# A change to a kernel

A Trainium2 kernel in Tile for eight cores. Each change is traced through the code before it is run; then its result is given, and at the end why.

## The inputs

From the reference program:

~~~python
kernel_name = 'mk_decoder_postln_d1_seqx_r4_97d4a1'
~~~

The reference program's inputs, by name, type and shape, before any split over the cores:

~~~text
x: bfloat16 [32, 128, 1024]
ctx_4096: bfloat16 [32, 128, 1024]
L0_attn_wq: bfloat16 [1024, 1024]
L0_attn_wk: bfloat16 [256, 1024]
L0_attn_wv: bfloat16 [256, 1024]
L0_attn_wo: bfloat16 [1024, 1024]
L0_xattn_weight: bfloat16 [128, 128, 3]
L0_ffn_A: bfloat16 [8, 16, 1024]
L0_ffn_B: bfloat16 [8, 1024, 16]
L0_ffn_Wr: bfloat16 [8, 1024]
L0_ffn_br: bfloat16 [8]
~~~

## The kernel

This version passes the check below.

~~~python
import math
import ml_dtypes
import numpy as np
from concourse import bass, mybir
from concourse.libnrt import PhysicalAddress, logical_to_physical_core_id
from concourse.kernels.custom_comms.operand import get_peer_info
B8 = ("core_a", "core_b", "hbm")
BF = mybir.dt.bfloat16
F32 = mybir.dt.float32
I32 = mybir.dt.int32
ACT = mybir.ActivationFunctionType
ALU = mybir.AluOpType
AX = mybir.AxisListType
ENG = mybir.EngineType
NB = 4
D = 1024
LN_EPS = 1e-5
COS_EPS = 1e-8
SCALE = 1.0 / math.sqrt(32.0)
HUGE = 3e38
SAFE = 1e30
def input_shard_spec():
    return {"x": (B8, None, None), "ctx_4096": (B8, None, None)}
def phys_of(logical):
    return PhysicalAddress.from_phys(logical_to_physical_core_id(logical))
def host_tables():
    ident = np.eye(128, dtype=np.float32)
    rot = np.zeros((128, 128), np.float32)
    for h in range(4):
        for d in range(16):
            rot[h * 32 + d, h * 32 + d + 16] = -1.0
            rot[h * 32 + d + 16, h * 32 + d] = 1.0
    up = np.arange(128)[None, :] >= np.arange(128)[:, None]
    mask_kq = np.where(up, HUGE, 0.0).astype(np.float32)
    mask_qk = np.where(up.T, HUGE, -HUGE).astype(np.float32)
    onehot = np.zeros((128, 64), np.float32)
    onehot[:, 31] = 1.0
    ones = np.ones((128, 128), np.float32)
    bf = np.concatenate([ident, rot.T, rot, mask_kq, mask_qk, ones, onehot], axis=1)
    inv = 1.0 / 10000.0 ** (np.arange(0, 32, 2, dtype=np.float32) / 32)
    fr = np.arange(128, dtype=np.float32)[:, None] * inv[None, :]
    emb = np.concatenate([fr, fr], axis=-1).T
    cs = np.concatenate([np.tile(np.cos(emb), (4, 1)), np.tile(np.sin(emb), (4, 1))], axis=1)
    return np.ascontiguousarray(bf.astype(ml_dtypes.bfloat16)), np.ascontiguousarray(cs.astype(np.float32))
def kernel(tc, ins, outs):
    nc = tc.nc
    x, ctx = ins["x"], ins["ctx_4096"]
    wq, wk, wv, wo = (ins["L0_attn_w" + s] for s in "qkvo")
    xw = ins["L0_xattn_weight"]
    fA, fB, fW, fb = (ins["L0_ffn_" + s] for s in ("A", "B", "Wr", "br"))
    out = outs[0]
    nc.scalar.preload_act_table_set("natural_log_exp_and_others")
    bf_np, cs_np = host_tables()
    bf_dram = nc.inline_tensor(bf_np, name="tab_bf")
    cs_dram = nc.inline_tensor(cs_np, name="tab_cs")
    with (
        tc.sbuf_pool(name="keep", bufs=1) as keep,
        tc.sbuf_pool(name="work", bufs=1) as work,
        tc.sbuf_pool(name="tiny", bufs=4) as tiny,
        tc.tile_pool(name="dram", bufs=1, space=bass.MemoryType.DRAM) as dram,
        tc.psum_pool(name="ps", bufs=1) as ps,
    ):
        def small(name):
            return ps.tile([128, 512], F32, tag="y", bufs=4, name=name)
        def smallb(name):
            return ps.tile([128, 8, 128], BF, tag="y", bufs=4, name=name)
        gath = dram.tile([NB, 7, 128, D], BF, name="gath")
        wr16 = dram.tile([16, D], BF, name="wr16")
        rnd = dram.tile([NB * D + 1], F32, name="rnd")
        simd = dram.tile([2, NB * D + 4], BF, name="simd")
        x_sb = keep.tile([128, NB, D], BF, name="x_sb")
        xT = keep.tile([128, 8, 512], BF, name="xT")
        wkT = keep.tile([128, 8, 256], BF, name="wkT")
        wvT = keep.tile([128, 8, 256], BF, name="wvT")
        wqT = keep.tile([128, 8, 2, 4, 128], BF, name="wqT")
        woT = keep.tile([128, 2, 4, D], BF, name="woT")
        wqN = [keep.tile([128, 8, 512], BF, name=f"wqN{c}") for c in range(2)]
        kT = keep.tile([128, 2, 2, 512], BF, name="kT")
        V = keep.tile([128, NB, 256], BF, name="V")
        t1 = keep.tile([128, 2, 4, 512], BF, name="t1")
        t2 = keep.tile([128, 2, 4, 512], BF, name="t2")
        attnT = keep.tile([128, 2, 4, 512], BF, name="attnT")
        S = keep.tile([128, 3, NB, D], BF, name="S")
        AT = keep.tile([128, 8, 144], BF, name="AT")
        Bt = keep.tile([128, 128, 8], BF, name="Bt")
        Wc = keep.tile([128, 3, 128], BF, name="Wc")
        brow = keep.tile([1, 8], BF, name="brow")
        tb = keep.tile([128, 832], BF, name="tb")
        cs = keep.tile([128, 256], F32, name="cs")
        epsln = keep.tile([128, 1], F32, name="epsln")
        acc = keep.tile([128, NB, 8], F32, name="acc")
        flag = keep.tile([1, NB], I32, name="flag")
        x1 = [keep.tile([128, D], BF, name=f"x1_{b}") for b in range(NB)]
        x2 = [keep.tile([128, D], BF, name=f"x2_{b}") for b in range(NB)]
        ot = [keep.tile([128, D], BF, name=f"ot_{b}") for b in range(NB)]
        loT = [keep.tile([128, 128], BF, name=f"loT_{b}") for b in range(NB)]
        ident, rotT, rot, mask_kq, mask_qk, ones = (tb[:, i * 128:(i + 1) * 128] for i in range(6))
        onehot = tb[:, 768:832]
        cosb = cs[:, 0:128].unsqueeze(1).to_broadcast([128, 4, 128])
        sinb = cs[:, 128:256].unsqueeze(1).to_broadcast([128, 4, 128])
        def v4(ap):
            return ap.rearrange("p (b s) -> p b s", b=4)
        def bsl(b):
            return slice(b * 128, (b + 1) * 128)
        nc.scalar.dma_start(out=cs[:], in_=cs_dram[:, :])
        nc.sync.dma_start(out=tb[:], in_=bf_dram[:, :])
        for b in range(NB):
            nc.sync.dma_start(out=x_sb[:, b, :], in_=x[b, :, :])
        for c in range(2):
            nc.sync.dma_start_transpose(wkT[:, :, bsl(c)], wk[bsl(c), :])
        def load_wq(c):
            for r in range(4):
                nc.sync.dma_start_transpose(wqN[c][:, :, bsl(r)], wq[bsl(c * 4 + r), :])
        load_wq(0)
        for c in range(2):
            nc.sync.dma_start_transpose(wvT[:, :, bsl(c)], wv[bsl(c), :])
        e = [work.tile([128, D], BF, tag="g", bufs=7, name=f"cx{b}") for b in range(NB)]
        for b in range(NB):
            nc.sync.dma_start(out=e[b][:], in_=ctx[b, :, :])
        load_wq(1)
        for t in range(8):
            nc.sync.dma_start_transpose(woT[:, :, :, bsl(t)].rearrange("p c r o -> p (c r) o"), wo[bsl(t), :])
        xwn = work.tile([128, 128, 3], BF, name="xwn")
        nc.sync.dma_start(out=xwn[:], in_=xw[:, :, :])
        nc.sync.dma_start(out=brow[:], in_=fb[:].unsqueeze(0))
        for i in range(2):
            nc.sync.dma_start(out=wr16[i * 8:(i + 1) * 8, :], in_=fW[:, :])
        bn = work.tile([128, 8, 8, 16], BF, name="bn")
        nc.sync.dma_start(out=bn[:].rearrange("p h o r -> p h (o r)"),
                          in_=fB[:, :, :].rearrange("h (p o) r -> p h (o r)", o=8))
        nc.sync.dma_start_transpose(AT[:, :, 0:128], fA[:, :, :].rearrange("h r d -> (h r) d"))
        nc.sync.dma_start_transpose(AT[:, :, 128:144], wr16[:, :])
        nc.vector.memset(epsln[:], LN_EPS)
        for b in range(NB):
            p = smallb("xp")
            for i in range(8):
                nc.tensor.transpose(p[:, i, :], x_sb[:, b, bsl(i)], ident)
            (nc.scalar.copy if b % 2 else nc.vector.tensor_copy)(xT[:, :, bsl(b)], p[:])
        kps = []
        for c in range(2):
            p = small("kp")
            for i in range(8):
                nc.tensor.matmul(p[:], wkT[:, i, bsl(c)], xT[:, i, :], start=(i == 0), stop=(i == 7))
            kc = work.tile([128, 512], BF, tag="kc", bufs=2, name="kc")
            ks = work.tile([128, 512], BF, tag="ks", bufs=2, name="ks")
            nc.vector.tensor_mul(v4(kc[:]), v4(p[:]), cosb)
            nc.vector.tensor_mul(v4(ks[:]), v4(p[:]), sinb)
            kps.append((kc, ks))
        for c in range(2):
            kc, ks = kps[c]
            p1, p2 = small("k1"), small("k2")
            nc.tensor.matmul(p1[:], ident, kc[:], start=True, stop=False)
            nc.tensor.matmul(p1[:], rotT, ks[:], start=False, stop=True)
            nc.scalar.copy(kT[:, 0, c, :], p1[:])
            nc.tensor.matmul(p2[:], rot, kc[:], start=True, stop=False)
            nc.tensor.matmul(p2[:], ident, ks[:], start=False, stop=True)
            nc.scalar.copy(kT[:, 1, c, :], p2[:])
        def v_proj():
            for b in range(NB):
                p = small("vp")
                for i in range(8):
                    nc.tensor.matmul(p[:, 0:256], xT[:, i, bsl(b)], wvT[:, i, :], start=(i == 0), stop=(i == 7))
                nc.scalar.copy(V[:, b, :], p[:, 0:256])
        def q_proj(c, g):
            p = small("qp")
            for i in range(8):
                nc.tensor.matmul(p[:], wqT[:, i, c, g, :], xT[:, i, :], start=(i == 0), stop=(i == 7))
            nc.vector.tensor_mul(v4(t1[:, c, g, :]), v4(p[:]), cosb)
            nc.vector.tensor_mul(v4(t2[:, c, g, :]), v4(p[:]), sinb)
        def q_perm(c):
            for r in range(4):
                nc.vector.tensor_copy(wqT[:, :, c, :, r * 32:(r + 1) * 32],
                                      wqN[c][:, :, bsl(r)].rearrange("p i (g d) -> p i g d", g=4))
        q_perm(0)
        for g in range(4):
            q_proj(0, g)
        v_proj()
        def attention(c, b):
            bs = bsl(b)
            for h in range(2):
                sc = ps.tile([128, 2, 512], F32, tag="sc", name="sc")
                for v, t in ((0, t1), (1, t2)):
                    for j in range(2):
                        r = h * 2 + j
                        rs = slice(r * 32, (r + 1) * 32)
                        nc.tensor.matmul(sc[:, j, :].rearrange("p (g q) -> p g q", g=4),
                                         kT[rs, v, c, bs], t[rs, c, :, bs], start=(v == 0), stop=(v == 1))
                P = work.tile([128, 2, 4, 128], BF, tag="P", bufs=4, name="P")
                Pv = P[:].rearrange("p r g q -> p (r g) q")
                nc.scalar.activation(P[:].rearrange("p r g q -> p r (g q)"), sc[:], ACT.Exp, scale=SCALE,
                                     accum_out=acc[:, b, c * 4 + h:c * 4 + h + 1])
                nc.gpsimd.affine_select(out=Pv, in_=Pv, pattern=[[0, 8], [1, 128]], compare_op=ALU.is_ge,
                                        fill=0.0, base=0, channel_multiplier=-1)
                ol = ps.tile([128, 2, 2, 128], F32, tag="ol", bufs=2, name="ol")
                for u in range(2):
                    for j in range(2):
                        hv = (c * 4 + h * 2 + j) * 32
                        lhs = ones[:, 0:32] if u else V[:, b, hv:hv + 32]
                        for g in range(4):
                            nc.tensor.matmul(ol[g * 32:(g + 1) * 32, u, j, :], lhs, P[:, j, g, :],
                                             start=True, stop=True)
                lr = work.tile([128, 2, 128], F32, tag="lr", bufs=2, name="lr")
                nc.scalar.activation(lr[:], ol[:, 1], ACT.Ln)
                rr = work.tile([128, 2, 128], F32, tag="rr", bufs=2, name="rr")
                nc.scalar.activation(rr[:], lr[:], ACT.Exp, scale=-1.0, accum_out=acc[:, b, c * 4 + 2 + h:c * 4 + 3 + h])
                nc.vector.tensor_mul(attnT[:, c, h * 2:h * 2 + 2, bs], ol[:, 0], rr[:])
        def attention_true_max(c, b):
            bs = bsl(b)
            ol = small("olm")
            for r in range(4):
                rs = slice(r * 32, (r + 1) * 32)
                hv = (c * 4 + r) * 32
                s = small("sm")
                for g in range(4):
                    for v, t in ((0, t1), (1, t2)):
                        nc.tensor.matmul(s[:, bsl(g)], t[rs, c, g, bs], kT[rs, v, c, bs], start=(v == 0), stop=(v == 1))
                sm = work.tile([128, 4, 128], F32, tag="sm", name="sm")
                nc.vector.tensor_tensor(sm[:], v4(s[:]), mask_qk.unsqueeze(1).to_broadcast([128, 4, 128]), ALU.min)
                m = tiny.tile([128, 4], F32, tag="m", name="m")
                nc.vector.tensor_reduce(m[:], sm[:], axis=AX.X, op=ALU.max)
                nm = tiny.tile([128, 4], F32, tag="nmx", name="nmx")
                nc.vector.tensor_scalar(nm[:], m[:], -SCALE, None, ALU.mult)
                pm = work.tile([128, 4, 128], BF, tag="P", bufs=4, name="pm")
                z = tiny.tile([128, 4], F32, tag="zx", name="zx")
                for g in range(4):
                    nc.scalar.activation(pm[:, g, :], sm[:, g, :], ACT.Exp, bias=nm[:, g:g + 1], scale=SCALE,
                                         accum_out=z[:, g:g + 1])
                rz = tiny.tile([128, 4], F32, tag="rzx", name="rzx")
                nc.vector.reciprocal(rz[:], z[:])
                nc.vector.tensor_mul(pm[:], pm[:], rz[:].unsqueeze(2).to_broadcast([128, 4, 128]))
                pt = smallb("pt")
                for g in range(4):
                    nc.tensor.transpose(pt[:, g, :], pm[:, g, :], ident)
                pts = work.tile([128, 512], BF, tag="ks", bufs=2, name="pts")
                nc.vector.tensor_copy(v4(pts[:]), pt[:, 0:4, :])
                for g in range(4):
                    nc.tensor.matmul(ol[g * 32:(g + 1) * 32, bsl(r)], V[:, b, hv:hv + 32], pts[:, bsl(g)],
                                     start=True, stop=True)
            nc.vector.tensor_copy(attnT[:, c, :, bs], v4(ol[:]))
        def layernorm(y, dst):
            st = tiny.tile([128, 2, 6], F32, tag="st", name="st")
            for h in range(2):
                nc.vector.bn_stats(st[:, h, :], y[h][:])
            mv = tiny.tile([128, 2], F32, tag="mv", name="mv")
            nc.vector.bn_aggr(mv[:], st[:])
            lv = tiny.tile([128, 1], F32, tag="lv", name="lv")
            nc.scalar.activation(lv[:], mv[:, 1:2], ACT.Ln, bias=epsln[:])
            rs = tiny.tile([128, 1], F32, tag="rs", name="rs")
            nc.scalar.activation(rs[:], lv[:], ACT.Exp, scale=-0.5)
            nb = tiny.tile([128, 1], F32, tag="nb", name="nb")
            nc.vector.tensor_scalar(dst[:, 0:512], y[0][:], mv[:, 0:1], rs[:], ALU.subtract, ALU.mult)
            nc.gpsimd.tensor_scalar(nb[:], mv[:, 0:1], rs[:], -1.0, ALU.mult, ALU.mult)
            nc.scalar.activation(dst[:, 512:1024], y[1][:], ACT.Identity, bias=nb[:], scale=rs[:])
        def stage_a(b):
            y = [small("y1a"), small("y1b")]
            for h in range(2):
                hs = slice(h * 512, (h + 1) * 512)
                nc.tensor.matmul(y[h][:], ident, x_sb[:, b, hs], start=True, stop=False)
                for i in range(8):
                    nc.tensor.matmul(y[h][:], attnT[:, i // 4, i % 4, bsl(b)], woT[:, i // 4, i % 4, hs],
                                     start=False, stop=(i == 7))
            layernorm(y, x1[b])
        def stage_b(b):
            g = [work.tile([128, D], BF, tag="g", bufs=7, name=f"g{k}") for k in range(3)]
            for k in (1, 0, 2):
                nc.vector.tensor_mul(g[k][:], x1[b][:], S[:, k, b, :])
            y = [small("y2a"), small("y2b")]
            for h in range(2):
                hs = slice(h * 512, (h + 1) * 512)
                nc.tensor.matmul(y[h][:], ident, x1[b][:, hs], start=True, stop=False)
                nc.tensor.matmul(y[h][:], Wc[:, 1, :], g[1][:, hs], start=False, stop=False)
                a0 = 1 if h == 0 else 0
                nc.tensor.matmul(y[h][:, a0:512], Wc[:, 0, :], g[0][:, h * 512 + a0 - 1:h * 512 + 511],
                                 start=False, stop=False)
                a1 = 512 if h == 0 else 511
                nc.tensor.matmul(y[h][:, 0:a1], Wc[:, 2, :], g[2][:, h * 512 + 1:h * 512 + 1 + a1],
                                 start=False, stop=True)
            layernorm(y, x2[b])
        def stage_c1(b):
            p = smallb("x2p")
            for i in range(8):
                nc.tensor.transpose(p[:, i, :], x2[b][:, bsl(i)], ident)
            x2T = work.tile([128, D], BF, tag="g", bufs=7, name="x2T")
            nc.vector.tensor_copy(x2T[:].rearrange("p (i s) -> p i s", i=8), p[:])
            f = small("f1")
            for i in range(8):
                nc.tensor.matmul(f[:, 0:136], x2T[:, bsl(i)], AT[:, i, 0:136], start=(i == 0), stop=False)
            nc.tensor.matmul(f[:, 128:136], ones[0:1, :], brow[:], start=False, stop=True)
            nm = tiny.tile([128, 1], F32, tag="nm", name="nm")
            nc.vector.tensor_reduce(nm[:], f[:, 128:136], axis=AX.X, op=ALU.max, negate=True)
            ex = tiny.tile([128, 8], F32, tag="ex", name="ex")
            z = tiny.tile([128, 1], F32, tag="z", name="z")
            nc.scalar.activation(ex[:], f[:, 128:136], ACT.Exp, bias=nm[:], accum_out=z[:])
            rz = tiny.tile([128, 1], F32, tag="rz", name="rz")
            nc.vector.reciprocal(rz[:], z[:])
            sx = tiny.tile([128, 8], F32, tag="sx", name="sx")
            nc.vector.tensor_scalar(sx[:], ex[:], rz[:], 16.0, ALU.mult, ALU.mult)
            lo_ = work.tile([128, 8, 16], BF, tag="lo", bufs=2, name="lo")
            nc.vector.tensor_mul(lo_[:], f[:, 0:128].rearrange("p (h r) -> p h r", h=8),
                                 sx[:].unsqueeze(2).to_broadcast([128, 8, 16]))
            p = smallb("lop")
            nc.tensor.transpose(p[:, 0, :], lo_[:].rearrange("p h r -> p (h r)"), ident)
            nc.vector.tensor_copy(loT[b][:], p[:, 0, :])
        def stage_c2(b):
            y = [small("y3a"), small("y3b")]
            for h in range(2):
                hs = slice(h * 512, (h + 1) * 512)
                nc.tensor.matmul(y[h][:], loT[b][:], Bt[:].rearrange("p a b -> p (a b)")[:, hs],
                                 start=True, stop=False)
                nc.tensor.matmul(y[h][:], ident, x2[b][:, hs], start=False, stop=True)
            layernorm(y, ot[b])
        def guard(b):
            lm = tiny.tile([128, 1], F32, tag="lm", name="lm")
            nc.vector.tensor_reduce(lm[:], acc[:, b, :], axis=AX.X, op=ALU.max)
            bad = tiny.tile([128, 1], BF, tag="bad", name="bad")
            nc.vector.tensor_scalar(bad[:], lm[:], SAFE, None, ALU.is_gt)
            pf = small("pf")
            nc.tensor.matmul(pf[0:1, 0:1], ones[:, 0:1], bad[:], start=True, stop=True)
            nc.vector.tensor_copy(flag[:, b:b + 1], pf[0:1, 0:1])
        def stage(s, b):
            {"A": stage_a, "B": stage_b, "C": stage_c1, "E": stage_c2, "G": guard,
             "0": lambda b: attention(0, b), "1": lambda b: attention(1, b)}[s](b)
        def stages(text):
            for s in text.split():
                stage(s[0], int(s[1]))
        attention(0, 0)
        pss = small("pss")
        for b in range(NB):
            e2 = work.tile([128, D], BF, tag="g", bufs=7, name="e2")
            nc.scalar.activation(e2[:], e[b][:], ACT.Square)
            ed = work.tile([128, D], BF, tag="g", bufs=7, name="ed")
            nc.gpsimd.memset(ed[:, 0:1], 0.0)
            nc.gpsimd.tensor_mul(ed[:, 1:D], e[b][:, 1:D], e[b][:, 0:D - 1])
            for j, src in ((0, e2), (1, ed)):
                for q in range(8):
                    m = b * 8 + q
                    nc.tensor.matmul(pss[0:32, j * 128:(j + 1) * 128], onehot[:, 31 - m:63 - m], src[:, bsl(q)],
                                     start=(m == 0 and j == 0), stop=(m == 31 and j == 1), skip_group_check=True)
        ss = work.tile([32, 256], F32, name="ss")
        nc.vector.tensor_copy(ss[:], pss[0:32, 0:256])
        lg = work.tile([32, 128], F32, name="lg")
        nc.vector.tensor_scalar(lg[:], ss[:, 0:128], COS_EPS * COS_EPS, None, ALU.max)
        nc.scalar.activation(lg[:], lg[:], ACT.Ln)
        rn = work.tile([32, 128], F32, name="rn")
        nc.scalar.activation(rn[:], lg[:], ACT.Exp, scale=-0.5)
        zz = work.tile([1, 2], F32, name="zz")
        nc.vector.memset(zz[:], 0.0)
        zb = work.tile([1, 8], BF, name="zb")
        nc.vector.memset(zb[:], 0.0)
        nc.sync.dma_start(out=rnd[0:1].unsqueeze(0), in_=zz[:, 0:1])
        nc.sync.dma_start(out=simd[:, 0:1].rearrange("j o -> o j"), in_=zb[:, 0:2])
        nc.sync.dma_start(out=simd[:, NB * D + 1:NB * D + 4].unsqueeze(0), in_=zb[:, 0:6].rearrange("o (j f) -> o j f", j=2))
        nc.sync.dma_start(out=rnd[1:NB * D + 1].rearrange("(q t) -> q t", t=128), in_=rn[:])
        rns = work.tile([32, 128], F32, name="rns")
        nc.sync.dma_start(out=rns[:], in_=rnd[0:NB * D].rearrange("(q t) -> q t", t=128))
        sim = work.tile([32, 2, 128], BF, name="sim")
        tmp = work.tile([32, 2, 128], F32, name="tmp")
        nc.vector.tensor_mul(tmp[:, 1, :], ss[:, 0:128], rn[:])
        nc.vector.tensor_mul(sim[:, 1, :], tmp[:, 1, :], rn[:])
        nc.vector.tensor_mul(tmp[:, 0, :], ss[:, 128:256], rn[:])
        nc.vector.tensor_mul(sim[:, 0, :], tmp[:, 0, :], rns[:])
        nc.sync.dma_start(out=simd[:, 1:NB * D + 1].rearrange("j (q t) -> q j t", t=128), in_=sim[:])
        for k in (1, 0, 2):
            lo = 0
            for j in range(3):
                hi = next((c for c in range(128) if (3 * c + k) // 128 > j), 128)
                off = 2 - k + (1 if j == 2 else 0)
                src = simd[j % 2, off:off + NB * D]
                nc.sync.dma_start(out=S[lo:hi, k, :, :].rearrange("p b f -> p (b f)"),
                                  in_=src.partition_broadcast(hi - lo))
                lo = hi
        bn2 = work.tile([128, 8, 8, 16], BF, name="bn2")
        nc.gpsimd.tensor_copy(bn2[:], bn[:].rearrange("p h o r -> p o h r"))
        p = smallb("bp")
        for i in range(8):
            nc.tensor.transpose(p[:, i, :], bn2[:, i].rearrange("p h r -> p (h r)"), ident)
        nc.scalar.copy(Bt[:].rearrange("p a b -> p b a"), p[:])
        p = smallb("xwp")
        for k in range(3):
            nc.tensor.transpose(p[:, k, :], xwn[:, :, k], ident)
        nc.scalar.copy(Wc[:], p[:, 0:3, :])
        q_perm(1)
        for g in range(4):
            q_proj(1, g)
        with tc.collective(replica_groups=[list(range(8))], shared_outs=[gath[:]], sems=4) as cc:
            def finish(b):
                fv = nc.values_load(flag[0:1, b:b + 1], min_val=0, max_val=128)
                with tc.If(fv > 0, preferred_fallthrough_block=False):
                    for c in range(2):
                        attention_true_max(c, b)
                    stages(f"A{b} B{b} C{b} E{b}")
                for arm in tc.SwitchCoreId(engines=[ENG.Pool, ENG.SP], n=128):
                    r = arm.logical % 8
                    if r == 0:
                        if b == 0:
                            cc.wait_entry_barrier(synchronizes=[gath[:]])
                        ov = out[:, :, :].rearrange("(r b) p f -> b r p f", b=NB)
                        nc.sync.dma_start(out=ov[b, 0], in_=ot[b][:])
                        inc = 0
                        for q in range(1, 8):
                            peer = get_peer_info(phys_of(arm.logical + q), arm.pa)
                            inc += peer.peer_dma_mask.bit_count()
                        cc.wait_inc(cc.sems[b], inc, acquire=[gath[:]])
                        nc.sync.dma_start(out=ov[b, 1:8], in_=gath[b])
                    else:
                        peer = get_peer_info(arm.pa, phys_of(arm.logical - r))
                        cc.remote_dma(gath[b, r - 1], ot[b][:], remote_sem=cc.sems[b],
                                      pid=peer.peer_pid, routing_id=peer.peer_routing_id,
                                      dma_engine_mask=peer.peer_dma_mask)
            stages("10 G0 01 A0 11 G1 B0 02 C0 A1 E0 12 G2 B1")
            finish(0)
            stages("03 C1 A2 E1 13 G3 B2")
            finish(1)
            stages("C2 A3 E2 B3")
            finish(2)
            stages("C3 E3")
            finish(3)
~~~

## The check

Each version is built for the chip and then run in the instruction-level simulator with its race detector on. The run must end, and the outputs must be finite and agree with the reference within bounds. A version can fail by a data race, a semaphore race, a deadlock, NaN or inf, wrong values, a read of memory that it has not written, or a refusal by the build. The simulator fills memory that was never written with NaN and refuses most reads of bytes that still belong to an earlier tile. Tile gives a tile its slot at its first write; tiles of one tag take their slots in the order in which the code first writes them, while other ready work may be reordered; a deadlock over slots is found when the kernel is built. The race detector takes semaphore waits and drains, with what follows from them, as order. Queue order serves between TensorE's matmuls and transposes, except in the row-tile case below; on another engine it does not order a compute instruction's write after an earlier compute instruction's read, whatever the distance. It also counts as data races, when nothing orders them, two engines on one PSUM bank and 32-partition quadrant, reads included; two matmuls from different row tiles of one tiling mode into one bank and quadrant; and two Pool instructions in which different Q7 cores both read or both write the same 16 partitions, the cores being counted from each operand's start partition. A wait on an engine's compute instruction covers its earlier compute instructions. Most reads of SBUF or PSUM bytes last written under another tensor's name are refused, padding included.

## Change 1, to the kernel above

~~~diff
--- before.py
+++ after.py
@@ -175,35 +175,37 @@
         for g in range(4):
             q_proj(0, g)
         v_proj()
-        def attention(c, b):
-            bs = bsl(b)
-            for h in range(2):
-                sc = ps.tile([128, 2, 512], F32, tag="sc", name="sc")
-                for v, t in ((0, t1), (1, t2)):
-                    for j in range(2):
-                        r = h * 2 + j
-                        rs = slice(r * 32, (r + 1) * 32)
-                        nc.tensor.matmul(sc[:, j, :].rearrange("p (g q) -> p g q", g=4),
-                                         kT[rs, v, c, bs], t[rs, c, :, bs], start=(v == 0), stop=(v == 1))
-                P = work.tile([128, 2, 4, 128], BF, tag="P", bufs=4, name="P")
-                Pv = P[:].rearrange("p r g q -> p (r g) q")
-                nc.scalar.activation(P[:].rearrange("p r g q -> p r (g q)"), sc[:], ACT.Exp, scale=SCALE,
-                                     accum_out=acc[:, b, c * 4 + h:c * 4 + h + 1])
-                nc.gpsimd.affine_select(out=Pv, in_=Pv, pattern=[[0, 8], [1, 128]], compare_op=ALU.is_ge,
-                                        fill=0.0, base=0, channel_multiplier=-1)
-                ol = ps.tile([128, 2, 2, 128], F32, tag="ol", bufs=2, name="ol")
-                for u in range(2):
-                    for j in range(2):
-                        hv = (c * 4 + h * 2 + j) * 32
-                        lhs = ones[:, 0:32] if u else V[:, b, hv:hv + 32]
-                        for g in range(4):
-                            nc.tensor.matmul(ol[g * 32:(g + 1) * 32, u, j, :], lhs, P[:, j, g, :],
-                                             start=True, stop=True)
-                lr = work.tile([128, 2, 128], F32, tag="lr", bufs=2, name="lr")
-                nc.scalar.activation(lr[:], ol[:, 1], ACT.Ln)
-                rr = work.tile([128, 2, 128], F32, tag="rr", bufs=2, name="rr")
-                nc.scalar.activation(rr[:], lr[:], ACT.Exp, scale=-1.0, accum_out=acc[:, b, c * 4 + 2 + h:c * 4 + 3 + h])
-                nc.vector.tensor_mul(attnT[:, c, h * 2:h * 2 + 2, bs], ol[:, 0], rr[:])
+        probs = {}
+        def att_scores(c, b, h):
+            sc = ps.tile([128, 2, 512], F32, tag="sc", name="sc")
+            for v, t in ((0, t1), (1, t2)):
+                for j in range(2):
+                    r = h * 2 + j
+                    rs = slice(r * 32, (r + 1) * 32)
+                    nc.tensor.matmul(sc[:, j, :].rearrange("p (g q) -> p g q", g=4),
+                                     kT[rs, v, c, bsl(b)], t[rs, c, :, bsl(b)], start=(v == 0), stop=(v == 1))
+            P = work.tile([128, 2, 4, 128], BF, tag="P", bufs=4, name="P")
+            Pv = P[:].rearrange("p r g q -> p (r g) q")
+            nc.scalar.activation(P[:].rearrange("p r g q -> p r (g q)"), sc[:], ACT.Exp, scale=SCALE,
+                                 accum_out=acc[:, b, c * 4 + h:c * 4 + h + 1])
+            nc.gpsimd.affine_select(out=Pv, in_=Pv, pattern=[[0, 8], [1, 128]], compare_op=ALU.is_ge,
+                                    fill=0.0, base=0, channel_multiplier=-1)
+            probs[c, b, h] = P
+        def att_values(c, b, h):
+            P = probs.pop((c, b, h))
+            ol = ps.tile([128, 2, 2, 128], F32, tag="ol", bufs=2, name="ol")
+            for u in (1, 0):
+                for j in range(2):
+                    hv = (c * 4 + h * 2 + j) * 32
+                    lhs = ones[:, 0:32] if u else V[:, b, hv:hv + 32]
+                    for g in range(4):
+                        nc.tensor.matmul(ol[g * 32:(g + 1) * 32, u, j, :], lhs, P[:, j, g, :],
+                                         start=True, stop=True)
+            lr = work.tile([128, 2, 128], F32, tag="lr", bufs=2, name="lr")
+            nc.scalar.activation(lr[:], ol[:, 1], ACT.Ln)
+            rr = work.tile([128, 2, 128], F32, tag="rr", bufs=2, name="rr")
+            nc.scalar.activation(rr[:], lr[:], ACT.Exp, scale=-1.0, accum_out=acc[:, b, c * 4 + 2 + h:c * 4 + 3 + h])
+            nc.vector.tensor_mul(attnT[:, c, h * 2:h * 2 + 2, bsl(b)], ol[:, 0], rr[:])
         def attention_true_max(c, b):
             bs = bsl(b)
             ol = small("olm")
@@ -237,158 +239,230 @@
                     nc.tensor.matmul(ol[g * 32:(g + 1) * 32, bsl(r)], V[:, b, hv:hv + 32], pts[:, bsl(g)],
                                      start=True, stop=True)
             nc.vector.tensor_copy(attnT[:, c, :, bs], v4(ol[:]))
-        def layernorm(y, dst):
-            st = tiny.tile([128, 2, 6], F32, tag="st", name="st")
-            for h in range(2):
-                nc.vector.bn_stats(st[:, h, :], y[h][:])
+        live = {}
+        def stats(key, h):
+            d = live[key]
+            if h == 0:
+                d["st"] = tiny.tile([128, 2, 6], F32, tag="st", name="st")
+            nc.vector.bn_stats(d["st"][:, h, :], d["y"][h][:])
+        def norm_scale(key):
+            d = live[key]
             mv = tiny.tile([128, 2], F32, tag="mv", name="mv")
-            nc.vector.bn_aggr(mv[:], st[:])
+            nc.vector.bn_aggr(mv[:], d["st"][:])
             lv = tiny.tile([128, 1], F32, tag="lv", name="lv")
             nc.scalar.activation(lv[:], mv[:, 1:2], ACT.Ln, bias=epsln[:])
             rs = tiny.tile([128, 1], F32, tag="rs", name="rs")
             nc.scalar.activation(rs[:], lv[:], ACT.Exp, scale=-0.5)
+            d["mv"], d["rs"] = mv, rs
+        def norm_apply(key, dst):
+            d = live.pop(key)
+            mv, rs, y = d["mv"], d["rs"], d["y"]
             nb = tiny.tile([128, 1], F32, tag="nb", name="nb")
+            nc.vector.tensor_scalar(nb[:], mv[:, 0:1], rs[:], -1.0, ALU.mult, ALU.mult)
             nc.vector.tensor_scalar(dst[:, 0:512], y[0][:], mv[:, 0:1], rs[:], ALU.subtract, ALU.mult)
-            nc.gpsimd.tensor_scalar(nb[:], mv[:, 0:1], rs[:], -1.0, ALU.mult, ALU.mult)
             nc.scalar.activation(dst[:, 512:1024], y[1][:], ACT.Identity, bias=nb[:], scale=rs[:])
-        def stage_a(b):
-            y = [small("y1a"), small("y1b")]
-            for h in range(2):
+        def stage_a(b, step):
+            key = ("A", b)
+            if step in "xy":
+                h = "xy".index(step)
+                if h == 0:
+                    live[key] = {"y": []}
+                else:
+                    stats(key, 0)
+                y = small("y1")
+                live[key]["y"].append(y)
                 hs = slice(h * 512, (h + 1) * 512)
-                nc.tensor.matmul(y[h][:], ident, x_sb[:, b, hs], start=True, stop=False)
+                nc.tensor.matmul(y[:], ident, x_sb[:, b, hs], start=True, stop=False)
                 for i in range(8):
-                    nc.tensor.matmul(y[h][:], attnT[:, i // 4, i % 4, bsl(b)], woT[:, i // 4, i % 4, hs],
+                    nc.tensor.matmul(y[:], attnT[:, i // 4, i % 4, bsl(b)], woT[:, i // 4, i % 4, hs],
                                      start=False, stop=(i == 7))
-            layernorm(y, x1[b])
-        def stage_b(b):
-            g = [work.tile([128, D], BF, tag="g", bufs=7, name=f"g{k}") for k in range(3)]
-            for k in (1, 0, 2):
-                nc.vector.tensor_mul(g[k][:], x1[b][:], S[:, k, b, :])
-            y = [small("y2a"), small("y2b")]
-            for h in range(2):
-                hs = slice(h * 512, (h + 1) * 512)
-                nc.tensor.matmul(y[h][:], ident, x1[b][:, hs], start=True, stop=False)
-                nc.tensor.matmul(y[h][:], Wc[:, 1, :], g[1][:, hs], start=False, stop=False)
-                a0 = 1 if h == 0 else 0
-                nc.tensor.matmul(y[h][:, a0:512], Wc[:, 0, :], g[0][:, h * 512 + a0 - 1:h * 512 + 511],
-                                 start=False, stop=False)
-                a1 = 512 if h == 0 else 511
-                nc.tensor.matmul(y[h][:, 0:a1], Wc[:, 2, :], g[2][:, h * 512 + 1:h * 512 + 1 + a1],
-                                 start=False, stop=True)
-            layernorm(y, x2[b])
-        def stage_c1(b):
-            p = smallb("x2p")
-            for i in range(8):
-                nc.tensor.transpose(p[:, i, :], x2[b][:, bsl(i)], ident)
-            x2T = work.tile([128, D], BF, tag="g", bufs=7, name="x2T")
-            nc.vector.tensor_copy(x2T[:].rearrange("p (i s) -> p i s", i=8), p[:])
-            f = small("f1")
-            for i in range(8):
-                nc.tensor.matmul(f[:, 0:136], x2T[:, bsl(i)], AT[:, i, 0:136], start=(i == 0), stop=False)
-            nc.tensor.matmul(f[:, 128:136], ones[0:1, :], brow[:], start=False, stop=True)
-            nm = tiny.tile([128, 1], F32, tag="nm", name="nm")
-            nc.vector.tensor_reduce(nm[:], f[:, 128:136], axis=AX.X, op=ALU.max, negate=True)
-            ex = tiny.tile([128, 8], F32, tag="ex", name="ex")
-            z = tiny.tile([128, 1], F32, tag="z", name="z")
-            nc.scalar.activation(ex[:], f[:, 128:136], ACT.Exp, bias=nm[:], accum_out=z[:])
-            rz = tiny.tile([128, 1], F32, tag="rz", name="rz")
-            nc.vector.reciprocal(rz[:], z[:])
-            sx = tiny.tile([128, 8], F32, tag="sx", name="sx")
-            nc.vector.tensor_scalar(sx[:], ex[:], rz[:], 16.0, ALU.mult, ALU.mult)
-            lo_ = work.tile([128, 8, 16], BF, tag="lo", bufs=2, name="lo")
-            nc.vector.tensor_mul(lo_[:], f[:, 0:128].rearrange("p (h r) -> p h r", h=8),
-                                 sx[:].unsqueeze(2).to_broadcast([128, 8, 16]))
-            p = smallb("lop")
-            nc.tensor.transpose(p[:, 0, :], lo_[:].rearrange("p h r -> p (h r)"), ident)
-            nc.vector.tensor_copy(loT[b][:], p[:, 0, :])
-        def stage_c2(b):
-            y = [small("y3a"), small("y3b")]
-            for h in range(2):
-                hs = slice(h * 512, (h + 1) * 512)
-                nc.tensor.matmul(y[h][:], loT[b][:], Bt[:].rearrange("p a b -> p (a b)")[:, hs],
-                                 start=True, stop=False)
-                nc.tensor.matmul(y[h][:], ident, x2[b][:, hs], start=False, stop=True)
-            layernorm(y, ot[b])
+            elif step == "m":
+                stats(key, 1)
+                norm_scale(key)
+            else:
+                norm_apply(key, x1[b])
+        def stage_b(b, step):
+            key = ("B", b)
+            if step == "x":
+                y = [small("y2a"), small("y2b")]
+                g = [work.tile([128, D], BF, tag="g", bufs=7, name=f"g{k}") for k in range(3)]
+                live[key] = {"y": y, "g": g}
+                nc.vector.tensor_mul(g[1][:], x1[b][:], S[:, 1, b, :])
+                for h in range(2):
+                    hs = slice(h * 512, (h + 1) * 512)
+                    nc.tensor.matmul(y[h][:], ident, x1[b][:, hs], start=True, stop=False)
+                for h in range(2):
+                    hs = slice(h * 512, (h + 1) * 512)
+                    nc.tensor.matmul(y[h][:], Wc[:, 1, :], g[1][:, hs], start=False, stop=False)
+                for k in (0, 2):
+                    nc.vector.tensor_mul(g[k][:], x1[b][:], S[:, k, b, :])
+            elif step == "y":
+                y, g = live[key]["y"], live[key]["g"]
+                for h in range(2):
+                    a0 = 1 if h == 0 else 0
+                    nc.tensor.matmul(y[h][:, a0:512], Wc[:, 0, :], g[0][:, h * 512 + a0 - 1:h * 512 + 511],
+                                     start=False, stop=False)
+                for h in range(2):
+                    a1 = 512 if h == 0 else 511
+                    nc.tensor.matmul(y[h][:, 0:a1], Wc[:, 2, :], g[2][:, h * 512 + 1:h * 512 + 1 + a1],
+                                     start=False, stop=True)
+            elif step == "m":
+                stats(key, 0)
+                stats(key, 1)
+                norm_scale(key)
+            else:
+                norm_apply(key, x2[b])
+        def stage_c(b, step):
+            key = ("C", b)
+            if step == "x":
+                p = smallb("x2p")
+                for i in range(8):
+                    nc.tensor.transpose(p[:, i, :], x2[b][:, bsl(i)], ident)
+                x2T = work.tile([128, D], BF, tag="g", bufs=7, name="x2T")
+                nc.vector.tensor_copy(x2T[:].rearrange("p (i s) -> p i s", i=8), p[:])
+                live[key] = x2T
+            elif step == "y":
+                x2T = live[key]
+                f = small("f1")
+                for i in range(8):
+                    nc.tensor.matmul(f[:, 0:136], x2T[:, bsl(i)], AT[:, i, 0:136], start=(i == 0), stop=False)
+                nc.tensor.matmul(f[:, 128:136], ones[0:1, :], brow[:], start=False, stop=True)
+                nm = tiny.tile([128, 1], F32, tag="nm", name="nm")
+                nc.vector.tensor_reduce(nm[:], f[:, 128:136], axis=AX.X, op=ALU.max, negate=True)
+                ex = tiny.tile([128, 8], F32, tag="ex", name="ex")
+                z = tiny.tile([128, 1], F32, tag="z", name="z")
+                nc.scalar.activation(ex[:], f[:, 128:136], ACT.Exp, bias=nm[:], accum_out=z[:])
+                live[key] = f, ex, z
+            else:
+                f, ex, z = live.pop(key)
+                rz = tiny.tile([128, 1], F32, tag="rz", name="rz")
+                nc.vector.reciprocal(rz[:], z[:])
+                sx = tiny.tile([128, 8], F32, tag="sx", name="sx")
+                nc.vector.tensor_scalar(sx[:], ex[:], rz[:], 16.0, ALU.mult, ALU.mult)
+                lo_ = work.tile([128, 8, 16], BF, tag="lo", bufs=2, name="lo")
+                nc.vector.tensor_mul(lo_[:], f[:, 0:128].rearrange("p (h r) -> p h r", h=8),
+                                     sx[:].unsqueeze(2).to_broadcast([128, 8, 16]))
+                p = smallb("lop")
+                nc.tensor.transpose(p[:, 0, :], lo_[:].rearrange("p h r -> p (h r)"), ident)
+                nc.vector.tensor_copy(loT[b][:], p[:, 0, :])
+        def stage_e(b, step):
+            key = ("E", b)
+            if step == "x":
+                y = [small("y3a"), small("y3b")]
+                live[key] = {"y": y}
+                for h in range(2):
+                    hs = slice(h * 512, (h + 1) * 512)
+                    nc.tensor.matmul(y[h][:], ident, x2[b][:, hs], start=True, stop=False)
+                for h in range(2):
+                    hs = slice(h * 512, (h + 1) * 512)
+                    nc.tensor.matmul(y[h][:], loT[b][:], Bt[:].rearrange("p a b -> p (a b)")[:, hs],
+                                     start=False, stop=True)
+            elif step == "m":
+                stats(key, 0)
+                stats(key, 1)
+                norm_scale(key)
+            else:
+                norm_apply(key, ot[b])
         def guard(b):
             lm = tiny.tile([128, 1], F32, tag="lm", name="lm")
             nc.vector.tensor_reduce(lm[:], acc[:, b, :], axis=AX.X, op=ALU.max)
             bad = tiny.tile([128, 1], BF, tag="bad", name="bad")
             nc.vector.tensor_scalar(bad[:], lm[:], SAFE, None, ALU.is_gt)
-            pf = small("pf")
-            nc.tensor.matmul(pf[0:1, 0:1], ones[:, 0:1], bad[:], start=True, stop=True)
-            nc.vector.tensor_copy(flag[:, b:b + 1], pf[0:1, 0:1])
-        def stage(s, b):
-            {"A": stage_a, "B": stage_b, "C": stage_c1, "E": stage_c2, "G": guard,
-             "0": lambda b: attention(0, b), "1": lambda b: attention(1, b)}[s](b)
-        def stages(text):
-            for s in text.split():
-                stage(s[0], int(s[1]))
-        attention(0, 0)
-        pss = small("pss")
-        for b in range(NB):
+            pf = ps.tile([128, 2, 2, 128], F32, tag="ol", bufs=2, name="pf")
+            nc.tensor.matmul(pf[0:1, 0, 0, 0:1], ones[:, 0:1], bad[:], start=True, stop=True)
+            nc.vector.tensor_copy(flag[:, b:b + 1], pf[0:1, 0, 0, 0:1])
+        prods = []
+        def products(b):
             e2 = work.tile([128, D], BF, tag="g", bufs=7, name="e2")
+            ed = work.tile([128, D], BF, tag="g", bufs=7, name="ed")
+            prods.append((e2, ed))
             nc.scalar.activation(e2[:], e[b][:], ACT.Square)
-            ed = work.tile([128, D], BF, tag="g", bufs=7, name="ed")
+            eng = nc.vector if b % 2 else nc.gpsimd
             nc.gpsimd.memset(ed[:, 0:1], 0.0)
-            nc.gpsimd.tensor_mul(ed[:, 1:D], e[b][:, 1:D], e[b][:, 0:D - 1])
-            for j, src in ((0, e2), (1, ed)):
+            eng.tensor_mul(ed[:, 1:D], e[b][:, 1:D], e[b][:, 0:D - 1])
+        sims = {}
+        def column_sums(b):
+            if b == 0:
+                sims["pss"] = small("pss")
+            pss = sims["pss"]
+            for j, src in enumerate(prods[b]):
                 for q in range(8):
                     m = b * 8 + q
                     nc.tensor.matmul(pss[0:32, j * 128:(j + 1) * 128], onehot[:, 31 - m:63 - m], src[:, bsl(q)],
                                      start=(m == 0 and j == 0), stop=(m == 31 and j == 1), skip_group_check=True)
-        ss = work.tile([32, 256], F32, name="ss")
-        nc.vector.tensor_copy(ss[:], pss[0:32, 0:256])
-        lg = work.tile([32, 128], F32, name="lg")
-        nc.vector.tensor_scalar(lg[:], ss[:, 0:128], COS_EPS * COS_EPS, None, ALU.max)
-        nc.scalar.activation(lg[:], lg[:], ACT.Ln)
-        rn = work.tile([32, 128], F32, name="rn")
-        nc.scalar.activation(rn[:], lg[:], ACT.Exp, scale=-0.5)
-        zz = work.tile([1, 2], F32, name="zz")
-        nc.vector.memset(zz[:], 0.0)
-        zb = work.tile([1, 8], BF, name="zb")
-        nc.vector.memset(zb[:], 0.0)
-        nc.sync.dma_start(out=rnd[0:1].unsqueeze(0), in_=zz[:, 0:1])
-        nc.sync.dma_start(out=simd[:, 0:1].rearrange("j o -> o j"), in_=zb[:, 0:2])
-        nc.sync.dma_start(out=simd[:, NB * D + 1:NB * D + 4].unsqueeze(0), in_=zb[:, 0:6].rearrange("o (j f) -> o j f", j=2))
-        nc.sync.dma_start(out=rnd[1:NB * D + 1].rearrange("(q t) -> q t", t=128), in_=rn[:])
-        rns = work.tile([32, 128], F32, name="rns")
-        nc.sync.dma_start(out=rns[:], in_=rnd[0:NB * D].rearrange("(q t) -> q t", t=128))
-        sim = work.tile([32, 2, 128], BF, name="sim")
-        tmp = work.tile([32, 2, 128], F32, name="tmp")
-        nc.vector.tensor_mul(tmp[:, 1, :], ss[:, 0:128], rn[:])
-        nc.vector.tensor_mul(sim[:, 1, :], tmp[:, 1, :], rn[:])
-        nc.vector.tensor_mul(tmp[:, 0, :], ss[:, 128:256], rn[:])
-        nc.vector.tensor_mul(sim[:, 0, :], tmp[:, 0, :], rns[:])
-        nc.sync.dma_start(out=simd[:, 1:NB * D + 1].rearrange("j (q t) -> q j t", t=128), in_=sim[:])
-        for k in (1, 0, 2):
-            lo = 0
-            for j in range(3):
-                hi = next((c for c in range(128) if (3 * c + k) // 128 > j), 128)
-                off = 2 - k + (1 if j == 2 else 0)
-                src = simd[j % 2, off:off + NB * D]
-                nc.sync.dma_start(out=S[lo:hi, k, :, :].rearrange("p b f -> p (b f)"),
-                                  in_=src.partition_broadcast(hi - lo))
-                lo = hi
-        bn2 = work.tile([128, 8, 8, 16], BF, name="bn2")
-        nc.gpsimd.tensor_copy(bn2[:], bn[:].rearrange("p h o r -> p o h r"))
-        p = smallb("bp")
-        for i in range(8):
-            nc.tensor.transpose(p[:, i, :], bn2[:, i].rearrange("p h r -> p (h r)"), ident)
-        nc.scalar.copy(Bt[:].rearrange("p a b -> p b a"), p[:])
-        p = smallb("xwp")
-        for k in range(3):
-            nc.tensor.transpose(p[:, k, :], xwn[:, :, k], ident)
-        nc.scalar.copy(Wc[:], p[:, 0:3, :])
+        def similarities():
+            pss = sims["pss"]
+            ss = work.tile([32, 256], F32, name="ss")
+            nc.vector.tensor_copy(ss[:], pss[0:32, 0:256])
+            lg = work.tile([32, 128], F32, name="lg")
+            nc.vector.tensor_scalar(lg[:], ss[:, 0:128], COS_EPS * COS_EPS, None, ALU.max)
+            nc.scalar.activation(lg[:], lg[:], ACT.Ln)
+            rn = work.tile([32, 128], F32, name="rn")
+            nc.scalar.activation(rn[:], lg[:], ACT.Exp, scale=-0.5)
+            zz = work.tile([1, 2], F32, name="zz")
+            nc.vector.memset(zz[:], 0.0)
+            zb = work.tile([1, 8], BF, name="zb")
+            nc.vector.memset(zb[:], 0.0)
+            nc.sync.dma_start(out=rnd[0:1].unsqueeze(0), in_=zz[:, 0:1])
+            nc.sync.dma_start(out=simd[:, 0:1].rearrange("j o -> o j"), in_=zb[:, 0:2])
+            nc.sync.dma_start(out=simd[:, NB * D + 1:NB * D + 4].unsqueeze(0), in_=zb[:, 0:6].rearrange("o (j f) -> o j f", j=2))
+            nc.sync.dma_start(out=rnd[1:NB * D + 1].rearrange("(q t) -> q t", t=128), in_=rn[:])
+            rns = work.tile([32, 128], F32, name="rns")
+            nc.sync.dma_start(out=rns[:], in_=rnd[0:NB * D].rearrange("(q t) -> q t", t=128))
+            sim = work.tile([32, 2, 128], BF, name="sim")
+            tmp = work.tile([32, 2, 128], F32, name="tmp")
+            nc.vector.tensor_mul(tmp[:, 1, :], ss[:, 0:128], rn[:])
+            nc.vector.tensor_mul(sim[:, 1, :], tmp[:, 1, :], rn[:])
+            nc.vector.tensor_mul(tmp[:, 0, :], ss[:, 128:256], rn[:])
+            nc.vector.tensor_mul(sim[:, 0, :], tmp[:, 0, :], rns[:])
+            nc.sync.dma_start(out=simd[:, 1:NB * D + 1].rearrange("j (q t) -> q j t", t=128), in_=sim[:])
+            for k in (1, 0, 2):
+                lo = 0
+                for j in range(3):
+                    hi = next((c for c in range(128) if (3 * c + k) // 128 > j), 128)
+                    off = 2 - k + (1 if j == 2 else 0)
+                    src = simd[j % 2, off:off + NB * D]
+                    nc.sync.dma_start(out=S[lo:hi, k, :, :].rearrange("p b f -> p (b f)"),
+                                      in_=src.partition_broadcast(hi - lo))
+                    lo = hi
+        def small_weights():
+            bn2 = work.tile([128, 8, 8, 16], BF, name="bn2")
+            nc.gpsimd.tensor_copy(bn2[:], bn[:].rearrange("p h o r -> p o h r"))
+            p = smallb("bp")
+            for i in range(8):
+                nc.tensor.transpose(p[:, i, :], bn2[:, i].rearrange("p h r -> p (h r)"), ident)
+            nc.scalar.copy(Bt[:].rearrange("p a b -> p b a"), p[:])
+            p = smallb("xwp")
+            for k in range(3):
+                nc.tensor.transpose(p[:, k, :], xwn[:, :, k], ident)
+            nc.scalar.copy(Wc[:], p[:, 0:3, :])
+        def run(text):
+            for t in text.split():
+                kind, n = t[0], int(t[1])
+                if kind in "SP":
+                    (att_scores if kind == "S" else att_values)(n, int(t[2]), "ab".index(t[3]))
+                elif kind in "ABCE":
+                    {"A": stage_a, "B": stage_b, "C": stage_c, "E": stage_e}[kind](n, t[2])
+                elif kind == "Q":
+                    q_proj(1, n)
+                elif kind == "Y":
+                    column_sums(n)
+                elif kind == "G":
+                    guard(n)
+                elif kind == "T":
+                    similarities()
+                elif kind == "W":
+                    small_weights()
         q_perm(1)
-        for g in range(4):
-            q_proj(1, g)
+        for b in range(NB):
+            products(b)
         with tc.collective(replica_groups=[list(range(8))], shared_outs=[gath[:]], sems=4) as cc:
             def finish(b):
                 fv = nc.values_load(flag[0:1, b:b + 1], min_val=0, max_val=128)
                 with tc.If(fv > 0, preferred_fallthrough_block=False):
                     for c in range(2):
                         attention_true_max(c, b)
-                    stages(f"A{b} B{b} C{b} E{b}")
+                    run(" ".join(f"{k[0]}{b}{i}" for k in ("Axymn", "Bxymn", "Cxyz", "Exmn") for i in k[1:]))
                 for arm in tc.SwitchCoreId(engines=[ENG.Pool, ENG.SP], n=128):
                     r = arm.logical % 8
                     if r == 0:
@@ -407,11 +481,15 @@
                         cc.remote_dma(gath[b, r - 1], ot[b][:], remote_sem=cc.sems[b],
                                       pid=peer.peer_pid, routing_id=peer.peer_routing_id,
                                       dma_engine_mask=peer.peer_dma_mask)
-            stages("10 G0 01 A0 11 G1 B0 02 C0 A1 E0 12 G2 B1")
-            finish(0)
-            stages("03 C1 A2 E1 13 G3 B2")
-            finish(1)
-            stages("C2 A3 E2 B3")
-            finish(2)
-            stages("C3 E3")
-            finish(3)
+            with tc.manual_schedule(engines={ENG.PE, ENG.Activation, ENG.DVE}):
+                run("S00a Y0 Y1 P00a S00b Q0 P00b S01a Y2 Y3 P01a S01b T0 Q1 P01b S02a Q2 P02a S02b Q3 P02b "
+                    "S10a W0 P10a S10b P10b S11a G0 A0x P11a S11b A0y P11b S03a A0m P03a S03b A0n G1 "
+                    "B0x P03b S12a A1x B0y B0m P12a S12b A1y B0n P12b C0x A1m G2 C0y A1n C0z E0x "
+                    "B1x E0m B1y E0n")
+                finish(0)
+                run("S13a A2x B1m P13a S13b A2y B1n P13b C1x A2m G3 C1y A2n C1z E1x B2x E1m B2y E1n")
+                finish(1)
+                run("A3x B2m A3y B2n C2x A3m C2y A3n C2z E2x B3x E2m B3y E2n")
+                finish(2)
+                run("B3m B3n C3x C3y C3z E3x E3m E3n")
+                finish(3)
~~~

### Trace

1. The hunks in order.
 - `attention` splits into `att_scores` (tags sc, P; columns of acc) and `att_values` (tags ol, lr, rr; attnT, columns of acc), with `probs` carrying P. The `u` loop becomes `(1, 0)`.
 - `layernorm` splits into `stats`, `norm_scale` and `norm_apply`, with state in `live`. `nb` moves from Pool to DVE.
 - Stages A, B, C and E become steps x, y, m/z and n. E adds `ident` first.
 - `guard` takes its PSUM tile from tag ol instead of y.
 - `products(b)` (tag g) is separated from `column_sums(b)`. Odd b uses DVE for ed.
 - `similarities`, `small_weights` and `run` wrap old code.
 - All four `products` run before the collective. The token list runs under `tc.manual_schedule` for PE, Activation and DVE.

2. Do the tokens parse to the intended indices? For "S12a", `n`=1, `t[2]`="2" and `t[3]`="a" give att_scores(1,2,0). "A0x" gives stage_a(0,"x"), and "T0" and "W0" use only `t[1]`. The string in `finish` expands to A0x A0y A0m A0n B0x … C0x C0y C0z E0x E0m E0n. Each S token has one P token later, so every `probs.pop` finds its key. `live` keys are (stage, b): the If of finish(0) uses ("A",0) to ("E",0), already popped, while ("B",1) stays pending and is untouched.

3. Do producers precede consumers?
 - Q0 to Q3 come before S10a, so t1 and t2 for c=1 exist. `q_perm(1)` comes before both.
 - A0x follows P00b and P10b; A1x follows P01b and P11b; A2x follows P02b and P12b; A3x follows P03b and P13b.
 - W0 (Wc, Bt) precedes B0x and E0x. T0 (source of S) precedes B0x, and Y3 precedes T0.
 - G0 follows P10b, G1 follows P11b, G2 follows P12b and G3 follows P13b, so all eight acc columns of each b are written. G1 sits before finish(0) and G3 before finish(1), so each flag is written before its load.

4. PSUM space is sc 2 banks, y 4 and ol 2: eight. Does tag y ever need a fifth slot?
 - Opening: pss holds one from Y0 to T0, and each qp holds one more until its two multiplications. After T0, bp and xwp take two at most.
 - First trip: A0x 1, A0y 2, A0n 0. B0x 2, A1x 3, A1y 4, B0n 2. C0x 3, then 2. C0y 3, A1n 1, C0z 2 then 0. E0x 2, B1x 4, E0n 2.
 - finish(0) is entered with the two B1 tiles held.
 - Middle: A2x 3, A2y 4, B1n 2, C1x 3 then 2, C1y 3, A2n 1, C1z 2 then 0, E1x 2, B2x 4, E1n 2. The third group repeats this with A3, B2, E2 and B3.
 - Last: B3n 0, C3x 1, C3y 1, C3z 2, E3x 2.
 The maximum is four, and each release is earlier in every engine's order than the write that needs it.

5. The If body runs with two y slots already taken. olm takes the third, and `s` the fourth; `s` ends with the ALU.min read, so `pt` can take that slot; `pt` ends with the copy to `pts` before the next `s`. After the copy out of olm, A uses two slots, B two, C at most two, E two. It fits. No P tile is live at any finish, so `pm` (tag P, four slots) is free of held tiles.

6. Tag g has seven slots and is the suspicious one, because `products` no longer alternates with column sums.
 - cx0 to cx3 take four; e2_0, ed_0 and e2_1 fill seven. ed_1 takes the slot of cx0, whose readers Square and `tensor_mul` are done. e2_2 takes that of cx1.
 - ed_2 finds cx2, cx3, e2_0, ed_0, e2_1, ed_1 and e2_2 live. cx2 cannot go, since ed_2 itself reads it. ed_2 must wait for e2_0 or ed_0, whose last reader is Y0, later in the code. Is that a cycle?

7. Y0 needs e2_0, ed_0, onehot and a y slot. On PE it has S00a ahead, which needs kT, t1, t2 and the free sc tile. None needs ed_2. Y0 then frees two slots: ed_2 on Pool, and e2_3 on Activation. ed_3 takes the slot of cx2 after ed_2, or that of e2_1 after Y1. Even if e2_3 stands on Activation ahead of the Exp of S00a, and ed_3 on DVE ahead of everything in the list, PE reaches Y0 and Y1 before P00a, the first token that needs that Exp. Y1 needs ed_1, whose DVE write comes before ed_3. Pool may hold ed_2 ahead of the affine_select of S00a, which again only delays P00a. So no cycle closes through the engine orders. A rule making the whole list wait for all earlier code would close one; the printed lines show only a list of three engines, and that rule is not visible.

8. Later use of g: g1, g0 and g2 are first written in that order, the last reader of g1 being in B's x step and that of g0 and g2 in B's y step. At most three plus x2T are live before the next B's x step. That closes at four of seven.

9. Could the new overlap of accumulation groups clear bits? The Trainium skill's PSUM page says a first matmul clears the whole bank in the quadrants it writes. B0 groups stay open while A1x starts, but each y tile is its own bank. pss has `start` only at m=0, j=0; between Y1 and Y2 other matmuls go to other banks. In `att_values` every ol matmul is start and stop, so the order of `u` does not matter to the data.

10. Could two engines meet in one bank? The Ln of `ol[:, 1]` is traced after the u=0 matmuls, and Tile's bank tracking orders it after them. `stats(key, 0)` reads y[0] while PE fills y[1]: two banks. In `norm_apply` DVE reads y[0] and Activation reads y[1]. pf sits in an ol slot released by DVE's multiplication, with columns and readers of its own. In sc the row tiles of j=0 and j=1 lie in different banks, and the next h waits for Exp.

11. New operands: `nb` on DVE is a [128,1] SBUF input, one fp32 pointer scalar and an immediate, all from partition 0. The odd `tensor_mul` reads bf16 from byte 2, legal under the SBUF page's element alignment. `ed[:, 0:1]` is still set by Pool, with bytes disjoint from 1:D. The swap in E leaves the same sum: `ident` starts, loT stops, each over 512 columns.

12. In-order DVE through T0: `sim[:, 0]` waits for rns, a DMA that depends on rn from Activation. Activation's earlier work there depends on PE tokens before T0, and on nothing DVE does later. Progress continues. tiny tags (four slots) hold mv, rs, st, nm, ex and z for at most two stages at once.

13. Weighing: no certain fault appears in data, banks, slots or indices. The riskiest new access is the write of ed_2 into a g slot that only Y0 frees. It is closed by `run("S00a Y0 Y1 P00a …`, which places Y0 ahead of anything that needs Activation, DVE or Pool work queued behind it. The residual risk is a build deadlock from how the manual list treats earlier code or Ifs. The forecast is a pass.

Verdict before the run: it passes the check (chance of passing: 73 in 100).

### Result

The version deadlocked.

~~~text
concourse.bass_interp.DeadlockException: Deadlock detected!
Tile sm_1176 (needed by I-1174, BassTileConditionalBlock from kernel.py::462) is waiting for a slot of tag 'y' of pool 'ps' (bufs=4); only 2 of that tag's slots are held (by y2a_1131, y2b_1132), but this control-flow block can't start until as many are free as its body uses.
If the tiles on a line above must be live at the same time, raise bufs= for their tag or give some of them another tag.
Core 0, ins I-1575, BassTileSwitchBlock from kernel.py::466 deadlocked waiting for instruction I-1574, InstActivation from kernel.py::263 to complete in instruction I-1575
Core 0, ins I-1575, BassTileSwitchBlock from kernel.py::466 deadlocked waiting for instruction I-1573, InstTensorScalarPtr from kernel.py::262 to complete in instruction I-1575
Core 0, ins I-1753, InstMatmult from kernel.py::185 deadlocked waiting for instruction I-1174, BassTileConditionalBlock from kernel.py::462 to start in instruction I-1753
Core 0, ins I-1754, InstMatmult from kernel.py::185 deadlocked waiting for instruction I-1753, InstMatmult from kernel.py::185 to start in instruction I-1754
Core 0, ins I-1755, InstMatmult from kernel.py::185 deadlocked waiting for instruction I-1754, InstMatmult from kernel.py::185 to start in instruction I-1755
Core 0, ins I-1758, InstActivation from kernel.py::189 deadlocked waiting for instruction I-1756, InstMatmult from kernel.py::185 to complete in instruction I-1758
Core 0, ins I-1758, InstActivation from kernel.py::189 deadlocked waiting fo
~~~

## Trying a fix

The message says that the conditional block I-1174, named through its tile sm_1176, waits for tag y: y2a_1131 and y2b_1132 hold two of four slots, and the block cannot start until as many are free as its body uses. The first list ends "B1x E0m B1y E0n", so B1's pair is open at finish(0). Its last readers, B1m and B1n, stand in the next list, and matmul I-1753 waits for the block to start: a cycle. Step 5 filled the two free slots one after another, but they are demanded at the start. The body's exact demand is not printed; it likely reaches all four. The message is cut. Closing only the B pair before each finish keeps the interleaving elsewhere. B2 before finish(1) and B3 before finish(2) repeat the slip.

~~~diff
--- before.py
+++ after.py
@@ -486,10 +486,10 @@
                     "S10a W0 P10a S10b P10b S11a G0 A0x P11a S11b A0y P11b S03a A0m P03a S03b A0n G1 "
                     "B0x P03b S12a A1x B0y B0m P12a S12b A1y B0n P12b C0x A1m G2 C0y A1n C0z E0x "
-                    "B1x E0m B1y E0n")
+                    "B1x E0m B1y E0n B1m B1n")
                 finish(0)
-                run("S13a A2x B1m P13a S13b A2y B1n P13b C1x A2m G3 C1y A2n C1z E1x B2x E1m B2y E1n")
+                run("S13a A2x P13a S13b A2y P13b C1x A2m G3 C1y A2n C1z E1x B2x E1m B2y E1n B2m B2n")
                 finish(1)
-                run("A3x B2m A3y B2n C2x A3m C2y A3n C2z E2x B3x E2m B3y E2n")
+                run("A3x A3y C2x A3m C2y A3n C2z E2x B3x E2m B3y E2n B3m B3n")
                 finish(2)
-                run("B3m B3n C3x C3y C3z E3x E3m E3n")
+                run("C3x C3y C3z E3x E3m E3n")
                 finish(3)
~~~

Every finish is now entered with no entry in live, so all four y slots, the P and g slots and the tiny tags can be released by instructions ahead of the block. Within the lists y still peaks at four, at B1x, B2x and B3x, and falls to zero after the moved steps. The kernel before the change also completed B before each finish. What remains is a second fault hidden by the deadlock, in the manual order of engines or in a race. Chance of passing: 85 in 100.

The patched version passed the check.

The run confirms that closing each B pair ahead of its `finish` ends the deadlock; it tested the moves only together and not on a chip, and left the body's demand, guessed as "likely reaches all four", open. "at B1x, B2x and B3x" omits A1y, where B0's pair and A1's also make four. The patch cures the fault, giving up the overlap of B's m and n steps with later lists.

## Why change 1 failed

A Tile If is scheduled as one unit, and the message states the slot rule: what counts is the number of free slots when the block starts, not whether the body could pass fewer round. Before the change `layernorm` ran inside `stage_b`, so each stage B released its pair before the next `finish`, and no y tile was live across an If.

On a chip. The build stops while the instructions are being ordered, so no program exists and nothing reaches a chip.

The trace in hindsight. Step 5 reached the place and closed it wrongly: "The If body runs with two y slots already taken" and "It fits". It let the body pass two slots round as ordinary code does.

Step 5 also put olm first and `s` after it. By first write, `s` and `pt` come before olm, which fits the tile that the message names.

Step 4's counts hold outside the If, but its peak of four says nothing about what the If requires. Step 13 named Ifs only as a residual risk, and its "no certain fault" falls with step 5. The tag g worry of steps 6 and 7 does not appear in the printed message, and the patched version passes with the opening tokens and `products` as they were.

To carry over. When a change splits stages so that tiles stay live across a Tile If under a fixed engine order, check per tag that the slots the body uses are free before the If starts. A peak-live count inside the body does not settle it.
